# A change to a kernel

A Trainium2 kernel in raw Bass. Each change is traced through the code before it is run; then its result is given, and at the end why.

## The inputs

From the reference program:

~~~python
kernel_name = 'mk_metaformer_d1_conv_nhwc256_r4_6f48cd'
~~~

The reference program's inputs, by name, type and shape:

~~~text
x: float32 [2, 128, 16, 64]
L0_conv_t_norm: float32 [6, 64]
L0_conv_t_Win: float32 [6, 64, 296]
L0_conv_t_cw: float32 [6, 4, 160]
L0_conv_t_cb: float32 [6, 160]
L0_conv_t_dtb: float32 [6, 8]
L0_conv_t_Alog: float32 [6, 8]
L0_conv_t_D: float32 [6, 8]
L0_conv_t_gn: float32 [6, 128]
L0_conv_t_Wout: float32 [6, 128, 64]
L0_conv_b_norm: float32 [6, 64]
L0_conv_b_Win: float32 [6, 64, 296]
L0_conv_b_cw: float32 [6, 4, 160]
L0_conv_b_cb: float32 [6, 160]
L0_conv_b_dtb: float32 [6, 8]
L0_conv_b_Alog: float32 [6, 8]
L0_conv_b_D: float32 [6, 8]
L0_conv_b_gn: float32 [6, 128]
L0_conv_b_Wout: float32 [6, 128, 64]
L0_ffn_gate_w: float32 [64, 16]
L0_ffn_gate_b: float32 [16]
L0_ffn_w1: float32 [16, 64, 128]
L0_ffn_w2: float32 [16, 64, 128]
L0_ffn_w3: float32 [16, 128, 64]
~~~

## The kernel

This version passes the check below. Parts that the changes do not touch are left out, as marked.

~~~python
from contextlib import ExitStack
import concourse.bass as bass
from concourse import mybir
ALU = mybir.AluOpType
ACT = mybir.ActivationFunctionType
AX = mybir.AxisListType
F32 = mybir.dt.float32
BF16 = mybir.dt.bfloat16
P = 128
NBATCH = 2
C = 64
TOK = 2048
NPAIR = TOK // P
NL = 6
DIN = 128
NST = 16
HEADS = 8
HD = DIN // HEADS
DCONV = 4
CONVD = DIN + 2 * NST
PROJ = 2 * DIN + 2 * NST + HEADS
SEQ = (128, 16)
QS = (P // SEQ[0], P // SEQ[1])
BANDS = 16
E = 16
HID = 128
BH = NBATCH * HEADS
PART = 32
NPART = 3
FAR = -30000.0
CK = 512
# ... lines 32 to 38 stand in the diff
W_NA = W_DTB + HEADS
W_ALL = W_NA + HEADS
def build(nc, a, out, n_layers=NL):
    with ExitStack() as ctx:
        def sb(name, shape, dt=F32):
            return ctx.enter_context(nc.sbuf_tensor(name, shape, dt))
        def sem(name):
            return ctx.enter_context(nc.semaphore(name))
        bank = [ctx.enter_context(nc.psum_tensor(f"bank{i}", [P, CK], F32)) for i in range(8)]
        ident = sb("ident", [P, P])
        identb = sb("identb", [P, P], BF16)
        tri = [sb("tri_time", [P, P]), sb("tri_bands", [P, P])]
        mean64 = sb("mean64", [P, P])
        ones3 = sb("ones3", [P, P], BF16)
        head_row = sb("head_row", [P, BH, P], BF16)
# ... lines 54 to 61 stand in the diff
        bcur = [sb(f"bcur{s}", [P, CONVD], BF16) for s in range(2)]
        x_io = [sb("x_time_in", [P, TOK]), sb("x_bands_in", [P, TOK])]
        wide = [(SEQ[s] + DCONV - 1) * QS[s] for s in range(2)]
        h_pad = [sb(f"h_pad{s}", [P, NPAIR, wide[s]]) for s in range(2)]
        slot = [[[sb(f"slot{s}{u}{b}", [P, wide[s]]) for b in range(2)] for u in range(2)] for s in range(2)]
        sq = sb("sq", [P, TOK])
        rstd = sb("rstd", [P, TOK])
        dtv = sb("dtv", [P, NPAIR * BH])
        dta = sb("dta", [P, NPAIR * BH])
        dtl = sb("dtl", [P, NPAIR * BH])
        dt_half = sb("dt_half", [P, NPAIR * BH])
        dta_log = sb("dta_log", [P, NPAIR * BH])
# ... lines 74 to 95 stand in the diff
        s_ld = sem("x_loaded")
        s_wld = sem("weights_loaded")
        s_const = sem("constants_made")
        s_wd = sem("weights_made")
        s_bld = sem("bias_rows_placed")
        s_ln = sem("norm_step")
        s_tp = sem("norm_transposed")
        s_x0 = sem("x0_ready")
# ... lines 104 to 109 left out
        wout_raw = rstd[:, 0:2 * NL * C].rearrange("p (s l n) -> p s l n", s=2, l=NL)
        small = sb("small", [P, 2, NL, 2])
        hd_raw = sb("hd_raw", [P, 2, NL, 2, HEADS])
        cb_raw = sb("cb_raw", [2 * NL * CONVD // 16, 16])
        cb_rest = sb("cb_rest", [2 * NL * CONVD // 16, 16])
        cb_part = sb("cb_part", [2 * NL * CONVD // 16, NPART, 16], BF16)
        CBROWS = NL * CONVD // 16
        names = ("t", "b")
# ... lines 118 to 124 stand in the diff
        s_sq, s_ms, s_lnv, s_rstd, s_h = (sem(n) for n in (
            "squares", "mean_squares", "log_var", "rstd_ready", "h_ready"))
        s_dtp, s_v, s_abs, s_e, s_l, s_dt, s_dta, s_cum = (sem(n) for n in (
            "dt_projected", "dt_biased", "dt_abs", "dt_exp", "dt_log1p", "dt_ready", "dta_ready", "cum_ready"))
        s_hi, s_rest, s_mid, s_lo, s_pt, s_ct = (sem(n) for n in (
# ... lines 130 to 141 stand in the diff
        xq = rstd[:, 0:CK]
        zflat = z_all[:].rearrange("p a b c -> p (a b c)")
        sil = [zflat[:, CK * i:CK * (i + 1)] for i in range(2)]
        hid = [zflat[:, CK * (2 + i):CK * (3 + i)] for i in range(3)]
        gate_w = sb("gate_w", [P, NBATCH, E])
        gate_b = sb("gate_b", [P, E])
        rank = sb("rank", [P, E])
        NT2 = NPAIR * NBATCH
# ... lines 150 to 154 left out
        s_out = sem("out_stored")
        s_ew = sem("expert_weights_loaded")
        s_bt2, s_x1, s_gate, s_mix, s_prob = (sem(n) for n in (
            "conv_transposed", "x1_ready", "gate_ready", "mix_step", "prob_exp"))
        s_xq, s_h12, s_sil, s_hid, s_eo, s_acc = (sem(n) for n in (
# ... lines 160 to 164 left out
        def lhs(s, ap, first):
            return ap[:, QS[s] * first:QS[s] * first + P]
        def x_tokens(s, j, n):
            if s == 0:
                return x_io[0][:].rearrange("p (t v) -> p t v", v=P)[:, bass.ds(j, n), :]
            v = x_io[1][:].rearrange("p (v t q) -> p t v q", v=BANDS, q=QS[1])
            return v[:, bass.ds(j, n), :, :]
        def in_tiles(s, ap):
            if s == 0:
                return ap.rearrange("p (t v) -> p t v", v=P)
            return ap.rearrange("p (t v q) -> p t v q", v=BANDS, q=QS[1])
        block = ctx.enter_context(nc.Block())
        @block.sync
        def _(sp):
# ... lines 179 to 181 left out
            for s, nm in enumerate(names):
                for d in range(2):
                    rows = slice(C * d, C * d + C)
                    sp.dma_start(win_raw[rows, s], a[f"{nm}_Win"].rearrange("l c n -> c l n")).then_inc(s_wld, 16)
                    sp.dma_start(small[rows, s, :, 0:1], a[f"{nm}_norm"].rearrange("l (c o) -> c l o", o=1),
                                 allow_slow_non_contiguous=True).then_inc(s_wld, 16)
                    sp.dma_start(cw_raw[rows, s], a[f"{nm}_cw"][:, d, :].partition_broadcast(C)).then_inc(s_wld, 16)
                    sp.dma_start(cw_raw2[rows, s], a[f"{nm}_cw"][:, 2 + d, :].partition_broadcast(C)).then_inc(s_wld, 16)
                sp.dma_start(small[:, s, :, 1:2], a[f"{nm}_gn"].rearrange("l (c o) -> c l o", o=1),
                                 allow_slow_non_contiguous=True).then_inc(s_wld, 16)
                sp.dma_start(wout_raw[:, s], a[f"{nm}_Wout"].rearrange("l c n -> c l n")).then_inc(s_wld, 16)
                sp.dma_start(hd_raw[:, s, :, 0, :], a[f"{nm}_D"].partition_broadcast(P)).then_inc(s_wld, 16)
                sp.dma_start(hd_raw[:, s, :, 1, :], a[f"{nm}_Alog"].partition_broadcast(P)).then_inc(s_wld, 16)
                sp.dma_start(wall[:, :, s, W_DTB:W_DTB + HEADS], a[f"{nm}_dtb"].partition_broadcast(P)).then_inc(s_wld, 16)
                sp.dma_start(cb_raw[CBROWS * s:CBROWS * (s + 1), :],
                             a[f"{nm}_cb"].rearrange("l n -> (l n)").rearrange("(p f) -> p f", f=16)).then_inc(s_wld, 16)
            sp.wait_ge(s_wd, WD_CB)
            sp.wait_ge(s_const, N_CONST)
            brow = ball[:].rearrange("p s l n -> p (s l n)")
            for r in range(NPART):
                sp.dma_start(brow[r:r + 1, :].rearrange("o (p f) -> o p f", f=16),
                             cb_part[:, r, :]).then_inc(s_bld, 16)
            with sp.Fori(0, n_layers) as layer:
                for s in range(2):
                    g = 2 * layer + s
                    def stage_in(m, u, first):
# ... lines 208 to 214 stand in the diff
                            sp.dma_start(slot[s][u][b][C:P, 0:wide[s] - QS[s]], src[:, QS[s]:wide[s]]).then_inc(s_st[u], 16)
                    sp.wait_ge(s_h, NCK * g + 1)
                    stage_in(0, 0, True)
                    stage_in(0, 1, True)
                    with sp.Fori(1, NPAIR // 2) as m:
                        stage_in(m, 0, False)
                        stage_in(m, 1, False)
            sp.wait_ge(s_x, NPAIR * 2 * n_layers)
            sp.wait_ge(s_y, NPAIR * 2 * n_layers)
            for b in range(2):
                rows = slice(C * b, C * b + C)
                sp.dma_start(w1s[rows], a["w1"].rearrange("e c h -> c e h")).then_inc(s_ew, 16)
                sp.dma_start(w2s[rows], a["w2"].rearrange("e c h -> c e h")).then_inc(s_ew, 16)
                sp.dma_start(gate_w[rows, b, :], a["gate_w"]).then_inc(s_ew, 16)
            sp.dma_start(w3s, a["w3"].rearrange("e h c -> h e c")).then_inc(s_ew, 16)
            sp.dma_start(gate_b[:], a["gate_b"].partition_broadcast(P)).then_inc(s_ew, 16)
            sp.wait_ge(s_acc, N_ACC)
# ... lines 232 to 234 left out
            sp.wait_ge(s_out, 16 * NBATCH)
        @block.gpsimd
        def _(pool):
            made = [0]
            def const(ins):
                made[0] += 1
                ins.then_inc(s_const, 1)
                pool.wait_ge(s_const, made[0])
# ... lines 243 to 266 left out
            blocks = slice(NPART * PART, P)
            v = head_neg[blocks].rearrange("p h (k t) -> p h k t", k=PART)
            const(pool.affine_select(out=v, in_=v, compare_op=ALU.is_ge, fill=FAR, base=0,
                                     pattern=[[0, BH], [1, PART], [0, P // PART]], channel_multiplier=-1))
            const(pool.memset(cum_t[:], 0.0))
            v = cum_t[blocks].rearrange("p h (k t) -> p h k t", k=PART)
            const(pool.affine_select(out=v, in_=v, compare_op=ALU.not_equal, fill=1.0, base=0,
                                     pattern=[[0, NPAIR], [-1, PART], [0, P // PART]], channel_multiplier=1))
# ... lines 275 to 281 stand in the diff
                const(pool.memset(h_pad[s][:], 0.0))
            const(pool.memset(gate_w[:], 0.0))
            const(pool.iota(rank[:], pattern=[[-1, E]], base=E, channel_multiplier=0,
                            allow_small_or_imprecise_dtypes=True))
            assert made[0] == N_CONST
            pool.wait_ge(s_wd, WD_ALL)
            pool.wait_ge(s_bld, 16 * NPART)
            with pool.Fori(0, n_layers) as layer:
                for s in range(2):
                    g = 2 * layer + s
                    pool.wait_ge(s_x, NPAIR * g)
                    pool.tensor_copy(wcur[s][:], wall[:, bass.ds(layer, 1), s, :].rearrange("p l n -> p (l n)")
                                     ).then_inc(s_wcur, 1)
                    pool.tensor_copy(bcur[s][:], ball[:, s, bass.ds(layer, 1), :].rearrange("p l n -> p (l n)")
                                     ).then_inc(s_wcur, 1)
                    pool.wait_ge(s_wcur, 2 * g + 2)
# ... lines 298 to 344 stand in the diff
            pe.wait_ge(s_const, N_CONST)
            def to_features(done, tiles, count):
                for j in range(NPAIR):
                    t = pe.transpose(bank[j // 4][:, P * (j % 4):P * (j % 4) + P], tiles(j), ident[:])
                    if j % 4 == 3:
# ... lines 350 to 352 left out
            with pe.Fori(0, n_layers) as layer:
                for s in range(2):
# ... lines 355 to 361 left out
                    for j in range(NPAIR):
                        if j % 4 == 0:
                            pe.wait_ge(s_h, NCK * g + j // 4 + 1)
                        mm = pe.matmul(bank[4][:, BH * j:BH * (j + 1)], lhs(s, hcols(s, j), DCONV - 1),
                                       w[:, W_DT:W_DT + BH], start=True, stop=True)
                    mm.then_inc(s_dtp, 1)
# ... lines 368 to 371 left out
                    for i in range(2):
                        ptb = bank[6 + i][:].bitcast(BF16)
                        for k in range(NPAIR // 2):
                            t = pe.transpose(ptb[0:NPART * PART, P * k:P * (k + 1)],
                                             parts[:, NPAIR // 2 * i + k].rearrange("p r h -> p (r h)"), identb[:])
                        t.then_inc(s_pt, 1)
                    def project(m, u, first):
# ... lines 379 to 409 stand in the diff
                        n = NPAIR * g + 2 * m + u
                        b, hh = q // 2, q % 2
                        if not first:
                            pe.wait_ge(s_exp, 4 * n + q - 1)
                        o = bank[2 + hh]
                        tile = cum_t[:, bass.ds(2 * m + u, 1), :].rearrange("p o t -> p (o t)")
                        h0 = HEADS * b + 4 * hh
                        pe.matmul(o[:], tile, head_neg[:, h0:h0 + 4, :].rearrange("p h t -> p (h t)"),
                                  start=True, stop=False, skip_group_check=True)
                        for h in range(4):
                            mm = pe.matmul(o[:, P * h:P * (h + 1)], head_row[:, h0 + h, :], tile,
                                           start=False, stop=(h == 3), skip_group_check=True)
# ... lines 422 to 453 stand in the diff
                        pr2 = (m - 1, u)
                        has_next = j is None or j + 1 < NPAIR
                        here = j is None or 0 <= j < NPAIR
                        if has_next:
                            project(*nxt, j is not None and j + 1 < 1)
# ... lines 459 to 465 stand in the diff
                        if has_next:
                            turn_bc(*nxt, j is not None and j + 1 < 1)
                        if here:
                            decays(m, u, 2, False)
# ... lines 470 to 482 stand in the diff
                        step(j // 2, j % 2, j)
            pe.wait_ge(s_x, NPAIR * 2 * n_layers)
            to_features(s_bt2, lambda j: x_io[0][:, P * j:P * j + P], 0)
            pe.wait_ge(s_x1, NCK)
# ... lines 487 to 489 left out
            for j in range(NPAIR):
                if j % 4 == 0:
                    pe.wait_ge(s_x0, NCK + j // 4 + 1)
                mm = pe.matmul(bank[4][:, NBATCH * E * j:NBATCH * E * (j + 1)], x_io[1][:, P * j:P * j + P],
                               gate_w[:].rearrange("p b e -> p (b e)"), start=True, stop=True)
            mm.then_inc(s_gate, 1)
            pe.wait_ge(s_mix, MIX_STEPS)
            with pe.Fori(0, NCK) as q:
                base = NSTEP * q
                def expert_in(i):
# ... lines 500 to 504 left out
                    rows = slice(C * b, C * b + C)
# ... lines 506 to 508 left out
                def expert_out(i):
# ... lines 510 to 513 left out
                    for t in range(4):
                        mm = pe.matmul(bank[6 + i % 2][:, C * t:C * (t + 1)], hid[i % 3][:, P * t:P * (t + 1)],
                                       w3s[:, e, :], start=True, stop=True)
                    mm.then_inc(s_eo, 1)
# ... lines 518 to 524 left out
        def _(act):
            def norm_scalar(k, eps):
                act.wait_ge(s_ln, LN_STEPS * k + 3)
                act.activation(x_io[1][:], sq[:], ACT.Square).then_inc(s_ln, 1)
                act.wait_ge(s_ln, LN_STEPS * k + 5)
                act.activation(stat2[:], stat2[:], ACT.Ln, bias=eps[:], scale=1.0 / C).then_inc(s_ln, 1)
                act.wait_ge(s_ln, LN_STEPS * k + 6)
                act.activation(stat2[:], stat2[:], ACT.Exp, scale=-0.5).then_inc(s_ln, 1)
            act.wait_ge(s_const, N_CONST)
# ... lines 534 to 536 left out
            with act.Fori(0, n_layers) as layer:
                for s in range(2):
                    g = 2 * layer + s
                    act.wait_ge(s_x0, NCK)
                    act.wait_ge(s_x, NPAIR * g)
                    for c in range(NCK):
                        act.activation(in_tiles(s, sq[:, CK * c:CK * (c + 1)]), x_tokens(s, 4 * c, 4),
                                       ACT.Square).then_inc(s_sq, 1)
                    for c in range(NCK):
                        act.wait_ge(s_ms, NCK * g + c + 1)
                        act.activation(rstd[:, CK * c:CK * (c + 1)], bank[c][:], ACT.Ln,
                                       bias=eps6[:]).then_inc(s_lnv, 1)
                    for c in range(NCK):
                        act.wait_ge(s_lnv, NCK * g + c + 1)
                        r = rstd[:, CK * c:CK * (c + 1)]
                        act.activation(r, r, ACT.Exp, scale=-0.5).then_inc(s_rstd, 1)
# ... lines 553 to 555 left out
                    act.activation(dta[:], dta[:], ACT.Exp, scale=-1.0).then_inc(s_e, 1)
                    act.wait_ge(s_e, g + 1)
                    act.activation(dtl[:], dta[:], ACT.Ln, bias=1.0).then_inc(s_l, 1)
                    act.wait_ge(s_cum, g + 1)
                    act.activation(parts[:, :, 0, 0:BH],
                                   bank[5][:, 0:NPAIR * BH].rearrange("p (j k) -> p j k", k=BH),
                                   ACT.Copy).then_inc(s_hi, 1)
                    act.wait_ge(s_pt, 2 * g + 1)
                    act.activation(cum_t[0:NPART * PART, 0:NPAIR // 2, :].rearrange("p j t -> p (j t)"),
                                   bank[6][:].bitcast(BF16)[0:NPART * PART, :], ACT.Copy).then_inc(s_ct, 1)
                    def tanh(m, u, first):
# ... lines 567 to 580 stand in the diff
                        if not first:
# ... lines 582 to 601 stand in the diff
                        pr2 = (m - 1, u)
                        has_next = j is None or j + 1 < NPAIR
                        here = j is None or 0 <= j < NPAIR
# ... lines 605 to 611 stand in the diff
                        if has_next:
                            copy_bc(*nxt)
                        if here:
# ... lines 615 to 624 stand in the diff
                        step(j // 2, j % 2, j)
            norm_scalar(1, eps5)
            act.wait_ge(s_mix, 3)
            act.activation(prob, prob, ACT.Exp).then_inc(s_prob, 1)
            act.wait_ge(s_x0, 2 * NCK)
            act.wait_ge(s_mix, MIX_STEPS)
            with act.Fori(0, NCK) as q:
                base = NSTEP * q
                act.wait_ge(s_acc, base)
                act.activation(xq, x_io[1][:, bass.ds(CK * q, CK)], ACT.Copy).then_inc(s_xq, 1)
                for i in range(NSTEP):
# ... lines 636 to 638 left out
                    act.activation(sil[i % 2], bank[2 * (i % 3)][:], ACT.Silu).then_inc(s_sil, 1)
        @block.vector
        def _(dve):
# ... lines 642 to 646 left out
            def norm_vector(k):
                dve.tensor_reduce(stat[:], xi, AX.X, ALU.add).then_inc(s_ln, 1)
                dve.wait_ge(s_ln, LN_STEPS * k + 1)
                dve.tensor_scalar(stat[:], stat[:], 1.0 / C, None, ALU.mult).then_inc(s_ln, 1)
                dve.wait_ge(s_ln, LN_STEPS * k + 2)
                dve.tensor_tensor(tm, xi, spread(stat[:], C), ALU.subtract).then_inc(s_ln, 1)
                dve.wait_ge(s_ln, LN_STEPS * k + 4)
                dve.tensor_reduce(stat2[:], sq2, AX.X, ALU.add).then_inc(s_ln, 1)
                dve.wait_ge(s_ln, LN_STEPS * k + 7)
                dve.tensor_tensor(tm, tm, spread(stat2[:], C), ALU.mult).then_inc(s_ln, 1)
            def from_banks(k, dst):
                for c in range(NCK):
                    dve.wait_ge(s_tp, NCK * k + c + 1)
                    dve.tensor_copy(dst[:, CK * c:CK * (c + 1)], bank[c][:]).then_inc(s_x0, 1)
            dve.wait_ge(s_const, N_CONST)
            dve.wait_ge(s_wld, 16 * N_WDMA)
            made = [0]
            def link(ins):
                made[0] += 1
                ins.then_inc(s_wd, 1)
# ... lines 667 to 695 left out
            dve.wait_ge(s_ld, 16 * NBATCH)
            norm_vector(0)
            from_banks(0, x_io[0])
            with dve.Fori(0, n_layers) as layer:
                for s in range(2):
                    g = 2 * layer + s
                    w = wcur[s]
                    for c in range(NCK):
# ... lines 704 to 707 left out
                        dve.tensor_tensor(h, x_tokens(s, 4 * c, 4), in_tiles(s, rstd[:, CK * c:CK * (c + 1)]),
                                          ALU.mult).then_inc(s_h, 1)
# ... lines 710 to 716 left out
                    dve.tensor_tensor(heads(dtv), heads(bank[4]), per_head(W_DTB), ALU.add).then_inc(s_v, 1)
                    dve.wait_ge(s_l, g + 1)
                    dve.scalar_tensor_tensor(out=dtl[:], in0=dtv[:], scalar=0.0, in1=dtl[:], op0=ALU.max,
                                             op1=ALU.add).then_inc(s_dt, 1)
                    dve.wait_ge(s_dt, 2 * g + 1)
                    dve.tensor_tensor(heads(dta_log), heads(dtl), per_head(W_NA), ALU.mult).then_inc(s_dta, 1)
                    dve.tensor_scalar(dt_half[:], dtl[:], 0.5, None, ALU.mult).then_inc(s_dt, 1)
# ... lines 724 to 726 left out
                    dve.tensor_tensor(r3, cum, parts[:, :, 0, 0:BH], ALU.subtract).then_inc(s_rest, 1)
                    dve.wait_ge(s_rest, g + 1)
                    dve.tensor_copy(parts[:, :, 1, 0:BH], r3).then_inc(s_mid, 1)
                    dve.wait_ge(s_mid, g + 1)
                    dve.tensor_tensor(parts[:, :, 2, 0:BH], r3, parts[:, :, 1, 0:BH], ALU.subtract).then_inc(s_lo, 1)
                    dve.wait_ge(s_pt, 2 * g + 2)
                    dve.tensor_copy(cum_t[0:NPART * PART, NPAIR // 2:, :].rearrange("p j t -> p (j t)"),
                                    bank[7][:].bitcast(BF16)[0:NPART * PART, :]).then_inc(s_ct, 1)
                    def gates(m, u, first):
# ... lines 736 to 756 stand in the diff
                    def weigh(m, u, q):
                        n, b, hh = NPAIR * g + 2 * m + u, q // 2, q % 2
                        dve.wait_ge(s_exp, 4 * n + q + 1)
                        if q == 0:
                            dve.wait_ge(s_gm, n + 1)
                        e = em[u][:, b, 4 * hh:4 * hh + 4, :]
                        dve.scalar_tensor_tensor(out=e, in0=e, scalar=1.0,
                                                 in1=gm[u][:, b:b + 1, :].to_broadcast([P, 4, P]),
                                                 op0=ALU.min, op1=ALU.mult).then_inc(s_m, 1)
# ... lines 766 to 788 stand in the diff
                        has_next = j is None or j + 1 < NPAIR
                        here = j is None or 0 <= j < NPAIR
                        if has_next:
                            gates(*nxt, j is not None and j + 1 < 2)
                        if j is None or 1 <= j <= NPAIR:
                            gate_y(*prv, j is not None and j - 1 < 2)
                        if here:
                            for q in range(4):
                                weigh(m, u, q)
# ... lines 798 to 807 stand in the diff
                        step(j // 2, j % 2, j)
            for c in range(NCK):
                dve.wait_ge(s_bt2, c + 1)
                v = x_in[:].rearrange("p j b c -> p (j b c)")[:, CK * c:CK * (c + 1)]
                dve.tensor_tensor(v, bank[c][:], v, ALU.add).then_inc(s_x1, 1)
            dve.wait_ge(s_x1, NCK)
            norm_vector(1)
            from_banks(1, x_io[1])
            made2 = [0]
            def mixed(ins):
                made2[0] += 1
                ins.then_inc(s_mix, 1)
# ... lines 820 to 848 left out
            with dve.Fori(0, NCK) as q:
                base = NSTEP * q
                def hidden(i):
# ... lines 852 to 854 left out
                    dve.tensor_tensor(hid[i % 3], sil[i % 2], bank[2 * (i % 3) + 1][:], ALU.mult).then_inc(s_hid, 1)
                def accumulate(i):
# ... lines 857 to 860 left out
                    for t in range(4):
                        v = x_in[:, bass.ds(4 * q + t, 1), b, :].rearrange("p o c -> p (o c)")
                        ins = dve.scalar_tensor_tensor(
# ... lines 864 to 866 left out
                    ins.then_inc(s_acc, 1)
# ... lines 868 to 891 left out
~~~

## The check

Each version is built for the chip and then run in the instruction-level simulator with its race detector on. The run must end, and the outputs must be finite and agree with the reference within bounds. A version can fail by a data race, a semaphore race, a deadlock, NaN or inf, wrong values, a read of memory that it has not written, or a refusal by the build. The simulator fills memory that was never written with NaN and refuses most reads of bytes that still belong to an earlier tile.

## Change 1, to the kernel above

~~~diff
--- before.py
+++ after.py
@@ -32,7 +32,8 @@
 NCK = TOK // CK
 W_C0 = 0
 W_C1 = W_C0 + CONVD
-W_DT = W_C1 + CONVD + DIN
+W_Z = W_C1 + CONVD
+W_DT = W_Z + DIN
 W_OUT = W_DT + BH
 W_D = W_OUT + C
 W_DTB = W_D + DIN
@@ -54,8 +55,8 @@
         head_neg = sb("head_neg", [P, BH, P], BF16)
         eps6 = sb("eps6", [P, 1])
         eps5 = sb("eps5", [P, 1])
-        eps2 = sb("eps2", [P, NBATCH])
-        mhalf = sb("mhalf", [P, NBATCH])
+        mhalf = sb("mhalf", [P, P])
+        ones64 = sb("ones64", [P, C])
         wall = sb("wall", [P, NL, 2, W_ALL])
         ball = sb("ball", [P, 2, NL, CONVD], BF16)
         wcur = [sb(f"wcur{s}", [P, W_ALL]) for s in range(2)]
@@ -74,22 +75,21 @@
         rest = sb("rest", [P, NPAIR * BH])
         parts = sb("parts", [P, NPAIR, NPART, PART], BF16)
         cum_t = sb("cum_t", [P, NPAIR, P], BF16)
-        th = sb("th", [P, NBATCH, CONVD + DIN])
+        th = sb("th", [P, NBATCH, CONVD])
+        thz = sb("thz", [P, NBATCH, P])
         xbc = [sb(f"xbc{u}", [P, NBATCH, CONVD]) for u in range(2)]
-        z_all = sb("z_all", [P, NPAIR, NBATCH, DIN])
-        bct = [sb(f"bct{u}", [NST, NBATCH, 2, P]) for u in range(2)]
+        z_all = sb("z_all", [P, NPAIR, NBATCH, P])
+        bt = [sb(f"bt{u}", [2 * PART, P]) for u in range(2)]
+        ct = [sb(f"ct{u}", [2 * PART, P]) for u in range(2)]
         gm = [sb(f"gm{u}", [P, NBATCH, P]) for u in range(2)]
         em = [sb(f"em{u}", [P, NBATCH, HEADS, P]) for u in range(2)]
-        xdt = [sb(f"xdt{u}", [P, NBATCH, DIN]) for u in range(2)]
+        xdt = [sb(f"xdt{u}", [P, NBATCH, HEADS // 2, 2, 2 * HD]) for u in range(2)]
         xd = [sb(f"xd{u}", [P, NBATCH, DIN]) for u in range(2)]
-        yd = sb("yd", [P, NBATCH, DIN])
-        yg = [sb(f"yg{u}", [P, NBATCH, DIN]) for u in range(2)]
-        ysq = sb("ysq", [P, DIN])
-        ss = [sb(f"ss{u}", [P, NBATCH]) for u in range(2)]
-        var = sb("var", [P, NBATCH])
-        rr = sb("rr", [P, NBATCH])
-        yr = [sb(f"yr{u}", [P, NBATCH, DIN]) for u in range(2)]
-        yt = sb("yt", [P, NBATCH, P])
+        yg = [sb(f"yg{u}", [P, NBATCH, P]) for u in range(2)]
+        ysq = [sb(f"ysq{u}", [P, NBATCH, P]) for u in range(2)]
+        var = [sb(f"var{u}", [P, P]) for u in range(2)]
+        rr = [sb(f"rr{u}", [P, P]) for u in range(2)]
+        on = [sb(f"on{u}", [P, P]) for u in range(2)]
         x_in = sb("x_in", [P, NPAIR, NBATCH, C])
         stat = sb("stat", [P, NPAIR * NBATCH])
         stat2 = sb("stat2", [P, NPAIR * NBATCH])
@@ -118,7 +118,7 @@
         N_WDMA = 28
         WD_CB = 4
         WD_ALL = 34
-        N_CONST = 49
+        N_CONST = 51
         LN_STEPS = 8
         MIX_STEPS = 24
         s_ea = sem("exp_a_log")
@@ -130,12 +130,13 @@
             "cum_hi", "cum_rest", "cum_mid", "cum_lo", "parts_transposed", "cum_t_ready"))
         s_wcur = sem("current_weights")
         s_st = [sem("slot0_staged"), sem("slot1_staged")]
-        s_proj, s_th, s_xbc, s_z, s_bt, s_btc, s_g, s_gm = (sem(n) for n in (
-            "projected", "tanh_done", "xbc_ready", "z_ready", "bc_transposed", "bc_copied", "g_ready", "gm_ready"))
-        s_seg, s_exp, s_m, s_xdt, s_xd, s_y, s_yd, s_yg = (sem(n) for n in (
-            "seg_ready", "exp_done", "m_ready", "xdt_ready", "xd_ready", "y_ready", "y_plus_d", "y_gated"))
-        s_ss, s_var, s_rr, s_yr, s_yt, s_ytc, s_o, s_x = (sem(n) for n in (
-            "ss_ready", "var_ready", "r_ready", "y_normed", "y_transposed", "yt_copied", "o_ready", "x_updated"))
+        s_proj, s_zp, s_th, s_thz, s_xbc, s_z, s_bt, s_btc, s_g, s_gm = (sem(n) for n in (
+            "projected", "z_projected", "tanh_done", "tanh_z_done", "xbc_ready", "z_ready", "bc_transposed",
+            "bc_copied", "g_ready", "gm_ready"))
+        s_seg, s_exp, s_m, s_xdt, s_xd, s_y, s_yg = (sem(n) for n in (
+            "seg_ready", "exp_done", "m_ready", "xdt_ready", "xd_ready", "y_ready", "y_gated"))
+        s_ysq, s_o, s_ss, s_var, s_rr, s_on, s_x = (sem(n) for n in (
+            "y_squared", "o_ready", "ss_ready", "var_ready", "r_ready", "o_normed", "x_updated"))
         w1s = em[0][:].rearrange("p a b c -> p (a b c)").rearrange("p (e h) -> p e h", e=E)
         w2s = em[1][:].rearrange("p a b c -> p (a b c)").rearrange("p (e h) -> p e h", e=E)
         w3s = h_pad[0][:].rearrange("p j v -> p (j v)")[:, 0:E * C].rearrange("p (e c) -> p e c", e=E)
@@ -208,7 +209,7 @@
                         j = 2 * m + u
                         if not first:
                             sp.wait_ge(s_h, NCK * (g + 1))
-                            sp.wait_ge(s_proj, NPAIR * g + j - 1)
+                            sp.wait_ge(s_zp, NPAIR * g + j - 1)
                         for b in range(2):
                             src = hcols(s, j)[C * b:C * b + C, :]
                             sp.dma_start(slot[s][u][b][0:C, :], src).then_inc(s_st[u], 16)
@@ -275,7 +276,9 @@
             const(pool.memset(eps6[:], 1e-6))
             const(pool.memset(eps5[:], 1e-5))
             const(pool.memset(mhalf[:], -0.5))
-            const(pool.memset(eps2[:], 1e-6))
+            const(pool.memset(ones64[:], 1.0))
+            for u in range(2):
+                const(pool.memset(xdt[u][:], 0.0))
             const(pool.memset(ball[:], 0.0))
             const(pool.memset(parts[:], 0.0))
             for s in range(2):
@@ -298,47 +301,50 @@
                     pool.wait_ge(s_dt, 2 * g + 2)
                     def x_dt(m, u, first):
                         j, n = 2 * m + u, NPAIR * g + 2 * m + u
-                        pool.wait_ge(s_xbc, 2 * n + 2)
+                        pool.wait_ge(s_xbc, n + 1)
                         if not first:
                             pool.wait_ge(s_y, n - 1)
-                        xs = xbc[u][:, :, 0:DIN]
+                        for b in range(NBATCH):
+                            for r in range(2):
+                                ins = pool.tensor_tensor(
+                                    out=xdt[u][:, b, :, r, HD * r:HD * (r + 1)],
+                                    in0=xbc[u][:, b, 0:DIN].rearrange("p (k r d) -> p k r d", r=2, d=HD)[:, :, r, :],
+                                    in1=dt_half[:, bass.ds(BH * j, BH)].rearrange(
+                                        "p (b k r) -> p b k r", b=NBATCH, r=2)[:, b, :, r:r + 1]
+                                        .to_broadcast([P, HEADS // 2, HD]),
+                                    op=ALU.mult)
+                        ins.then_inc(s_xdt, 1)
                         pool.tensor_tensor(
-                            out=xdt[u][:].rearrange("p b (h d) -> p b h d", h=HEADS),
-                            in0=xs.rearrange("p b (h d) -> p b h d", h=HEADS),
-                            in1=dt_half[:, bass.ds(BH * j, BH)].rearrange("p (b h o) -> p b h o", b=NBATCH, o=1)
-                                .to_broadcast([P, NBATCH, HEADS, HD]),
-                            op=ALU.mult).then_inc(s_xdt, 1)
-                        if not first:
-                            pool.wait_ge(s_yd, n - 1)
-                        pool.tensor_tensor(
-                            out=xd[u][:], in0=xs,
+                            out=xd[u][:], in0=xbc[u][:, :, 0:DIN],
                             in1=wcur[s][:, W_D:W_D + DIN].rearrange("p (o d) -> p o d", o=1)
                                 .to_broadcast([P, NBATCH, DIN]),
                             op=ALU.mult).then_inc(s_xd, 1)
                     def norm(m, u, first):
-                        n = NPAIR * g + 2 * m + u
-                        pool.wait_ge(s_ss, 2 * n + 2)
-                        pool.tensor_tensor(out=var[:], in0=ss[u][:], in1=eps2[:], op=ALU.add).then_inc(s_var, 1)
+                        n, j = NPAIR * g + 2 * m + u, 2 * m + u
                         pool.wait_ge(s_var, n + 1)
-                        pool.tensor_tensor(out=rr[:], in0=var[:], in1=mhalf[:], op=ALU.pow).then_inc(s_rr, 1)
-                        pool.wait_ge(s_rr, n + 1)
-                        if not first:
-                            pool.wait_ge(s_yt, n - 1)
-                        pool.tensor_tensor(
-                            out=yr[u][:], in0=yg[u][:],
-                            in1=rr[:].rearrange("p (b o) -> p b o", o=1).to_broadcast([P, NBATCH, DIN]),
-                            op=ALU.mult).then_inc(s_yr, 1)
+                        if not first:
+                            pool.wait_ge(s_on, n - 1)
+                        pool.tensor_tensor(out=rr[u][:], in0=var[u][:], in1=mhalf[:], op=ALU.pow).then_inc(s_rr, 1)
+                    def add_x(m, u):
+                        n, j = NPAIR * g + 2 * m + u, 2 * m + u
+                        pool.wait_ge(s_on, n + 1)
+                        o = x_io[1 - s][:].rearrange("p (t v) -> p t v", v=P)[:, bass.ds(j, 1), :]
+                        if s == 1:
+                            o = o.rearrange("p t (q v) -> p t v q", v=SEQ[1])
+                        pool.tensor_tensor(out=o, in0=in_tiles(s, on[u][:]), in1=x_tokens(s, j, 1),
+                                           op=ALU.add).then_inc(s_x, 1)
                     def step(m, u, j=None):
                         if j is None or j + 1 < NPAIR:
                             x_dt(m + (u + 1) // 2, (u + 1) % 2, j is not None and j + 1 < 2)
-                        if j is None or j >= 1:
-                            norm(m + (u - 1) // 2, (u - 1) % 2, j is not None and j - 1 < 2)
-                    for j in range(-1, 2):
+                        if j is None or j >= 2:
+                            norm(m - 1, u, j is not None and j - 2 < 2)
+                            add_x(m - 1, u)
+                    for j in range(-1, 4):
                         step(j // 2, j % 2, j)
-                    with pool.Fori(1, NPAIR // 2 - 1) as m:
+                    with pool.Fori(2, NPAIR // 2 - 1) as m:
                         step(m, 0)
                         step(m, 1)
-                    for j in range(NPAIR - 2, NPAIR + 1):
+                    for j in range(NPAIR - 2, NPAIR + 2):
                         step(j // 2, j % 2, j)
         @block.tensor
         def _(pe):
@@ -379,31 +385,39 @@
                         n = NPAIR * g + 2 * m + u
                         pe.wait_ge(s_st[u], 64 * ((NPAIR // 2) * g + m + 1))
                         if not first:
+                            pe.wait_ge(s_xbc, n)
+                        for b in range(2):
+                            src = slot[s][u][b][:]
+                            o = bank[0][:, CONVD * b:CONVD * (b + 1)]
+                            pe.matmul(o, ones3[:], bcur[s][:], start=True, stop=False, skip_group_check=True)
+                            pe.matmul(o, lhs(s, src, 0), w[:, W_C0:W_C0 + CONVD], start=False,
+                                      stop=False, skip_group_check=True)
+                            mm = pe.matmul(o, lhs(s, src, 2), w[:, W_C1:W_C1 + CONVD],
+                                           start=False, stop=True, skip_group_check=True)
+                        mm.then_inc(s_proj, 1)
+                        if not first:
                             pe.wait_ge(s_z, n)
                         for b in range(2):
-                            src = slot[s][u][b][:]
-                            o = bank[b]
-                            pe.matmul(o[:, 0:CONVD], ones3[:], bcur[s][:], start=True, stop=False,
-                                      skip_group_check=True)
-                            pe.matmul(o[:, 0:CONVD], lhs(s, src, 0), w[:, W_C0:W_C0 + CONVD], start=False,
-                                      stop=False, skip_group_check=True)
-                            mm = pe.matmul(o[:, 0:CONVD + DIN], lhs(s, src, 2), w[:, W_C1:W_C1 + CONVD + DIN],
-                                           start=False, stop=True, skip_group_check=True)
-                        mm.then_inc(s_proj, 1)
+                            mm = pe.matmul(bank[1][:, P * b:P * (b + 1)], w[C:P, W_Z:W_Z + DIN],
+                                           lhs(s, slot[s][u][b][C:P], 2), start=True, stop=True)
+                        mm.then_inc(s_zp, 1)
                     def turn_bc(m, u, first):
                         n = NPAIR * g + 2 * m + u
-                        pe.wait_ge(s_xbc, 2 * n + 2)
+                        pe.wait_ge(s_xbc, n + 1)
                         if not first:
                             pe.wait_ge(s_gm, n)
-                        for b in range(2):
-                            for k in range(2):
-                                t = pe.transpose(bank[4][0:NST, (2 * b + k) * P:(2 * b + k + 1) * P],
-                                                 xbc[u][:, b, DIN + NST * k:DIN + NST * (k + 1)], ident[:])
+                        for k in range(2):
+                            for b in range(2):
+                                row = PART * (2 * k + b)
+                                t = pe.matmul(bank[4][row:row + NST, 0:P],
+                                              xbc[u][:, b, DIN + NST * k:DIN + NST * (k + 1)], ident[:],
+                                              start=True, stop=True)
                         t.then_inc(s_bt, 1)
                     def b_dot_c(m, u):
-                        pe.wait_ge(s_btc, NPAIR * g + 2 * m + u + 1)
+                        pe.wait_ge(s_btc, 2 * (NPAIR * g + 2 * m + u) + 2)
                         for b in range(2):
-                            mm = pe.matmul(bank[4][:, P * b:P * (b + 1)], bct[u][:, b, 0, :], bct[u][:, b, 1, :],
+                            rows = slice(PART * b, PART * b + NST)
+                            mm = pe.matmul(bank[4][:, P * (1 + b):P * (2 + b)], bt[u][rows, :], ct[u][rows, :],
                                            start=True, stop=True)
                         mm.then_inc(s_g, 1)
                     def decays(m, u, q, first):
@@ -422,32 +436,35 @@
                         mm.then_inc(s_seg, 1)
                     def mix_states(m, u, first):
                         n = NPAIR * g + 2 * m + u
-                        pe.wait_ge(s_m, 4 * n + 4)
-                        pe.wait_ge(s_xdt, n + 1)
-                        if not first:
-                            pe.wait_ge(s_yd, n)
+                        pe.wait_ge(s_xd, n + 1)
+                        if not first:
+                            pe.wait_ge(s_yg, n)
                         for b in range(2):
-                            for h in range(HEADS):
-                                mm = pe.matmul(bank[5][:, DIN * b + HD * h:DIN * b + HD * (h + 1)], em[u][:, b, h, :],
-                                               xdt[u][:, b, HD * h:HD * (h + 1)], start=True, stop=True)
+                            pe.matmul(bank[5][:, P * b:P * (b + 1)], xd[u][:, b, :], ident[:], start=True,
+                                      stop=False, skip_group_check=True)
+                            pe.wait_ge(s_m, 4 * n + 2 * b + 2)
+                            for r in range(2):
+                                for k in range(HEADS // 2):
+                                    mm = pe.matmul(bank[5][PART * k:PART * (k + 1), P * b:P * (b + 1)],
+                                                   xdt[u][:, b, k, r, :], em[u][:, b, 2 * k + r, :],
+                                                   start=False, stop=(r == 1), skip_group_check=True)
                         mm.then_inc(s_y, 1)
-                    def turn_y(m, u, first):
-                        n = NPAIR * g + 2 * m + u
-                        pe.wait_ge(s_yr, n + 1)
-                        if not first:
-                            pe.wait_ge(s_ytc, n)
-                        for b in range(2):
-                            t = pe.transpose(bank[6][:, P * b:P * (b + 1)], yr[u][:, b, :], ident[:])
-                        t.then_inc(s_yt, 1)
                     def project_out(m, u, first):
                         n = NPAIR * g + 2 * m + u
-                        pe.wait_ge(s_ytc, n + 1)
-                        if not first:
-                            pe.wait_ge(s_x, n)
+                        pe.wait_ge(s_yg, n + 1)
+                        if not first:
+                            pe.wait_ge(s_on, n)
                         for b in range(2):
-                            mm = pe.matmul(bank[7][C * b:C * (b + 1), 0:P], w[:, W_OUT:W_OUT + C], yt[:, b, :],
+                            mm = pe.matmul(bank[6][C * b:C * (b + 1), 0:P], w[:, W_OUT:W_OUT + C], yg[u][:, b, :],
                                            start=True, stop=True)
                         mm.then_inc(s_o, 1)
+                        pe.wait_ge(s_ysq, n + 1)
+                        if not first:
+                            pe.wait_ge(s_var, n)
+                        for b in range(2):
+                            mm = pe.matmul(bank[7][C * b:C * (b + 1), 0:P], ones64[:], ysq[u][:, b, :],
+                                           start=True, stop=True)
+                        mm.then_inc(s_ss, 1)
                     def step(m, u, j=None):
                         nxt = (m + (u + 1) // 2, (u + 1) % 2)
                         prv = (m + (u - 1) // 2, (u - 1) % 2)
@@ -459,7 +476,7 @@
                         if j is None or 1 <= j <= NPAIR:
                             mix_states(*prv, j is not None and j - 1 < 1)
                         if j is None or j >= 2:
-                            turn_y(*pr2, j is not None and j - 2 < 1)
+                            project_out(*pr2, j is not None and j - 2 < 1)
                         if here:
                             decays(m, u, 0, j == 0)
                             decays(m, u, 1, j == 0)
@@ -470,13 +487,11 @@
                             decays(m, u, 3, False)
                         if has_next:
                             b_dot_c(*nxt)
-                        if j is None or j >= 2:
-                            project_out(*pr2, j is not None and j - 2 < 1)
                     step(-1, 1, -1)
                     pe.wait_ge(s_ct, 2 * (g + 1))
-                    for j in range(2):
+                    for j in range(4):
                         step(j // 2, j % 2, j)
-                    with pe.Fori(1, NPAIR // 2 - 1) as m:
+                    with pe.Fori(2, NPAIR // 2 - 1) as m:
                         step(m, 0)
                         step(m, 1)
                     for j in range(NPAIR - 2, NPAIR + 2):
@@ -567,14 +582,18 @@
                         n = NPAIR * g + 2 * m + u
                         act.wait_ge(s_proj, n + 1)
                         if not first:
+                            act.wait_ge(s_xbc, n)
+                        act.activation(th[:].rearrange("p b c -> p (b c)"), bank[0][:, 0:NBATCH * CONVD], ACT.Tanh,
+                                       scale=0.5).then_inc(s_th, 1)
+                        act.wait_ge(s_zp, n + 1)
+                        if not first:
                             act.wait_ge(s_z, n)
-                        for b in range(2):
-                            act.activation(th[:, b, :], bank[b][:, 0:CONVD + DIN], ACT.Tanh,
-                                           scale=0.5).then_inc(s_th, 1)
+                        act.activation(thz[:].rearrange("p b c -> p (b c)"), bank[1][:, 0:NBATCH * P], ACT.Tanh,
+                                       scale=0.5).then_inc(s_thz, 1)
                     def copy_bc(m, u):
                         act.wait_ge(s_bt, NPAIR * g + 2 * m + u + 1)
-                        act.activation(bct[u][:].rearrange("p b k t -> p (b k t)"), bank[4][0:NST, :],
-                                       ACT.Copy).then_inc(s_btc, 1)
+                        act.activation(bt[u][:], bank[4][0:2 * PART, 0:P], ACT.Copy).then_inc(s_btc, 1)
+                        act.activation(ct[u][:], bank[4][2 * PART:P, 0:P], ACT.Copy).then_inc(s_btc, 1)
                     def exps(m, u, q, first):
                         n = NPAIR * g + 2 * m + u
                         act.wait_ge(s_seg, 4 * n + q + 1)
@@ -582,20 +601,18 @@
                             act.wait_ge(s_y, n - 1)
                         act.activation(em[u][:, q // 2, 4 * (q % 2):4 * (q % 2) + 4, :].rearrange("p h t -> p (h t)"),
                                        bank[2 + q % 2][:], ACT.Exp).then_inc(s_exp, 1)
-                    def squares(m, u):
+                    def squares(m, u, first):
                         n = NPAIR * g + 2 * m + u
                         act.wait_ge(s_yg, n + 1)
-                        for b in range(2):
-                            act.wait_ge(s_ss, 2 * n + b)
-                            act.activation(ysq[:], yg[u][:, b, :], ACT.Square, scale=0.5 * DIN ** -0.5,
-                                           accum_out=ss[u][:, b:b + 1]).then_inc(s_ss, 1)
-                    def copy_yt(m, u, first):
+                        if not first:
+                            act.wait_ge(s_ss, n - 1)
+                        act.activation(ysq[u][:], yg[u][:], ACT.Square, scale=0.5 * DIN ** -0.5).then_inc(s_ysq, 1)
+                    def add_eps(m, u, first):
                         n = NPAIR * g + 2 * m + u
-                        act.wait_ge(s_yt, n + 1)
-                        if not first:
-                            act.wait_ge(s_o, n)
-                        act.activation(yt[:].rearrange("p b t -> p (b t)"), bank[6][:, 0:2 * P],
-                                       ACT.Copy).then_inc(s_ytc, 1)
+                        act.wait_ge(s_ss, n + 1)
+                        if not first:
+                            act.wait_ge(s_rr, n - 1)
+                        act.activation(var[u][:], bank[7][:, 0:P], ACT.Identity, bias=eps6[:]).then_inc(s_var, 1)
                     def step(m, u, j=None):
                         nxt = (m + (u + 1) // 2, (u + 1) % 2)
                         prv = (m + (u - 1) // 2, (u - 1) % 2)
@@ -605,7 +622,7 @@
                         if has_next:
                             tanh(*nxt, j is not None and j + 1 < 1)
                         if j is None or j >= 2:
-                            copy_yt(*pr2, j is not None and j - 2 < 1)
+                            add_eps(*pr2, j is not None and j - 2 < 2)
                         if here:
                             exps(m, u, 0, j is not None and j < 2)
                             exps(m, u, 1, j is not None and j < 2)
@@ -615,10 +632,10 @@
                             exps(m, u, 2, j is not None and j < 2)
                             exps(m, u, 3, j is not None and j < 2)
                         if j is None or 1 <= j <= NPAIR:
-                            squares(*prv)
-                    for j in range(-1, 2):
+                            squares(*prv, j is not None and j - 1 < 2)
+                    for j in range(-1, 4):
                         step(j // 2, j % 2, j)
-                    with act.Fori(1, NPAIR // 2 - 1) as m:
+                    with act.Fori(2, NPAIR // 2 - 1) as m:
                         step(m, 0)
                         step(m, 1)
                     for j in range(NPAIR - 2, NPAIR + 2):
@@ -736,21 +753,19 @@
                         n, j = NPAIR * g + 2 * m + u, 2 * m + u
                         if not first:
                             dve.wait_ge(s_xd, n - 1)
-                        for b in range(2):
-                            dve.wait_ge(s_th, 2 * n + b + 1)
-                            dve.scalar_tensor_tensor(out=xbc[u][:, b, :], in0=th[:, b, 0:CONVD], scalar=1.0,
-                                                     in1=bank[b][:, 0:CONVD], op0=ALU.add, op1=ALU.mult
-                                                     ).then_inc(s_xbc, 1)
-                        for b in range(2):
-                            ins = dve.scalar_tensor_tensor(
-                                out=z_all[:, bass.ds(j, 1), b, :].rearrange("p o d -> p (o d)"),
-                                in0=th[:, b, CONVD:], scalar=1.0, in1=bank[b][:, CONVD:CONVD + DIN],
-                                op0=ALU.add, op1=ALU.mult)
-                            if b == 1:
-                                ins.then_inc(s_z, 1)
+                        dve.wait_ge(s_th, n + 1)
+                        dve.scalar_tensor_tensor(
+                            out=xbc[u][:].rearrange("p b c -> p (b c)"), in0=th[:].rearrange("p b c -> p (b c)"),
+                            scalar=1.0, in1=bank[0][:, 0:NBATCH * CONVD], op0=ALU.add, op1=ALU.mult
+                            ).then_inc(s_xbc, 1)
+                        dve.wait_ge(s_thz, n + 1)
+                        dve.scalar_tensor_tensor(
+                            out=z_all[:, bass.ds(j, 1), :, :].rearrange("p o b t -> p (o b t)"),
+                            in0=thz[:].rearrange("p b t -> p (b t)"), scalar=1.0, in1=bank[1][:, 0:NBATCH * P],
+                            op0=ALU.add, op1=ALU.mult).then_inc(s_z, 1)
                     def mask(m, u):
                         dve.wait_ge(s_g, NPAIR * g + 2 * m + u + 1)
-                        dve.scalar_tensor_tensor(out=gm[u][:], in0=bank[4][:, 0:2 * P].rearrange("p (b t) -> p b t", b=2),
+                        dve.scalar_tensor_tensor(out=gm[u][:], in0=bank[4][:, P:3 * P].rearrange("p (b t) -> p b t", b=2),
                                                  scalar=0.25,
                                                  in1=tri[s][:].rearrange("p (o t) -> p o t", o=1).to_broadcast([P, 2, P]),
                                                  op0=ALU.mult, op1=ALU.mult).then_inc(s_gm, 1)
@@ -766,23 +781,19 @@
                     def gate_y(m, u, first):
                         n, j = NPAIR * g + 2 * m + u, 2 * m + u
                         dve.wait_ge(s_y, n + 1)
-                        dve.wait_ge(s_xd, n + 1)
-                        dve.tensor_tensor(yd[:], bank[5][:, 0:2 * DIN].rearrange("p (b d) -> p b d", b=2), xd[u][:],
-                                          ALU.add).then_inc(s_yd, 1)
-                        dve.wait_ge(s_yd, n + 1)
                         dve.wait_ge(s_z, n + 1)
                         if not first:
-                            dve.wait_ge(s_yr, n - 1)
-                        dve.tensor_tensor(yg[u][:], yd[:], z_all[:, bass.ds(j, 1), :, :].rearrange("p o b d -> p (o b) d"),
+                            dve.wait_ge(s_ss, n - 1)
+                        dve.tensor_tensor(yg[u][:], bank[5][:, 0:2 * P].rearrange("p (b t) -> p b t", b=2),
+                                          z_all[:, bass.ds(j, 1), :, :].rearrange("p o b t -> p (o b) t"),
                                           ALU.mult).then_inc(s_yg, 1)
-                    def add_x(m, u):
-                        n, j = NPAIR * g + 2 * m + u, 2 * m + u
+                    def norm_out(m, u, first):
+                        n = NPAIR * g + 2 * m + u
                         dve.wait_ge(s_o, n + 1)
-                        o = x_io[1 - s][:].rearrange("p (t v) -> p t v", v=P)[:, bass.ds(j, 1), :]
-                        if s == 1:
-                            o = o.rearrange("p t (q v) -> p t v q", v=SEQ[1])
-                        d = in_tiles(s, bank[7][:, 0:P])
-                        dve.tensor_tensor(o, d, x_tokens(s, j, 1), ALU.add).then_inc(s_x, 1)
+                        dve.wait_ge(s_rr, n + 1)
+                        if not first:
+                            dve.wait_ge(s_x, n - 1)
+                        dve.tensor_tensor(on[u][:], bank[6][:, 0:P], rr[u][:], ALU.mult).then_inc(s_on, 1)
                     def step(m, u, j=None):
                         nxt = (m + (u + 1) // 2, (u + 1) % 2)
                         prv = (m + (u - 1) // 2, (u - 1) % 2)
@@ -798,10 +809,10 @@
                         if has_next:
                             mask(*nxt)
                         if j is None or j >= 2:
-                            add_x(m - 1, u)
-                    for j in range(-1, 2):
+                            norm_out(m - 1, u, j is not None and j - 2 < 2)
+                    for j in range(-1, 4):
                         step(j // 2, j % 2, j)
-                    with dve.Fori(1, NPAIR // 2 - 1) as m:
+                    with dve.Fori(2, NPAIR // 2 - 1) as m:
                         step(m, 0)
                         step(m, 1)
                     for j in range(NPAIR - 2, NPAIR + 2):
~~~

### Trace

1. Hunks in order.
- Constants: `W_Z` is named, and `W_DT` keeps its value (2·160+128 = 448).
- Buffers: `eps2` goes, `mhalf` grows to [P,P], `ones64` is new. `bct` becomes `bt`/`ct`, `xdt` is zero-padded to 32 columns per head pair, and `yd`, `yr`, `yt`, `ss` go. `thz`, `on` and per-slot `ysq`, `var`, `rr` arrive.
- `N_CONST` 49 to 51, and the semaphore lists.
- SP: waits `s_zp` instead of `s_proj`.
- Pool: new memsets; `x_dt` in four pieces, `norm` on [P,P], `add_x` moved here.
- PE: conv into bank 0, z into bank 1, `turn_bc` and `b_dot_c` in bank 4, y transposed in bank 5, output in bank 6, sum of squares in bank 7.
- ACT: `tanh` split, two copies in `copy_bc`, `squares`, `add_eps`.
- DVE: `gates`, `mask`, `gate_y`, `norm_out`. On Pool, PE, ACT and DVE the peels run to j=3 and the loops start at 2.

2. Constants. Minus `eps2`, plus `ones64`, plus two `xdt` memsets: 49−1+1+2 = 51, which matches. Space: gains are 504+256+2048 (`xdt`)+1536+1016+1016+1024. Losses are 8+2048 (`bct` to `bt`/`ct`)+1024+16+2048+1024. The growth is about 1.2 KiB; the full total cannot be formed.

3. Loop coverage. Peel j=−1..3, `Fori(2, 7)` gives j=4..13, the tail gives 14..17 (PE runs −1 separately). Pool `norm(m - 1, u)` covers items 0..15, and so does `norm_out`.

4. Does the z matmul use the right rows? `slot[..][C:P]` holds columns `QS:wide`, so offset 2 reads shift 3, the current token. It ends at 2·QS+128 = wide−QS, exactly the staged width. K=64 sits at partition 64 on both operands. The z weights in rows 0:C lie in left-out lines; a projection of one token needs only the rows C:P.

5. Bank 0: b takes columns 160b..160b+160, 320 in all. The second `start=True` clears bits of a finished group, so nothing is lost. Rewriting waits `s_xbc ≥ n`. DVE had waited `s_th`, so both readers of item n−1 are finished. Bank 1 is closed by `pe.wait_ge(s_z, n)`. SP's `s_zp ≥ NPAIR*g + j - 1` covers both reads of the slot two items back.

6. `x_dt`: `out` is [P,4,16], `in0` [P,4,16], `in1` [P,4,1] broadcast. PE no longer waits `s_xdt`; it waits `s_xd ≥ n+1`, set by the next Pool instruction. Is `xdt` then complete? The Trainium skill's GPSIMD page says an instruction completes only when all eight cores are done, and the tensor engine page calls GPSIMD strict FIFO per Q7. Each core finishes its share of the four pieces before its share of `xd`, so the wait covers them. Reuse of both buffers is held by `pool.wait_ge(s_y, n - 1)`.

7. `mix_states`: `xd.T` starts bank 5 for b over 128 partitions. Then 32-row pieces accumulate at partitions 32k, heads 2k and 2k+1 filling halves 0:16 and 16:32, with the other half zero from the memset. For b=1 the clear comes after b=0 has finished. `s_m ≥ 4n+2b+2` is exactly the two weighs of that b. Different column tiles hold disjoint quadrants, and the stationary operand always spans all 128 rows.

8. `turn_bc` puts B at partitions 0 and 32, C at 64 and 96, 16 rows each. `copy_bc` reads rows 16..31 and 48..63 as well. Were these ever written? The dt matmuls filled `bank[4][:, 0:256]` on all 128 partitions earlier in the phase. The bytes are finite and stale, and `b_dot_c` reads only `PART*b : PART*b+NST`.

9. `b_dot_c`, each trip:
`rows = slice(PART * b, PART * b + NST)`, output `bank[4][:, P * (1 + b):P * (2 + b)]`.
For b=0 both operands start at SBUF partition 0, K=16, row tile 0. For b=1 they start at 32, row tile 32. Both write all 128 partitions of bank 4, columns 128..255 and 256..383. Before the change both used `bct[u]` at partition 0, one row tile.
Does anything order them? The only wait is `s_btc ≥ 2n+2`, ahead of both; nothing stands between. The skill's tensor engine page says matmuls on distinct row groups run concurrently. Its PSUM page says different row tiles may not access one bank at the same time, that software must synchronise them, and that such writes of one tiling mode into one bank × quadrant raise a collision. N=128 here, well past the width at which the error was measured. Queue order and completion order do not separate two writes that overlap while streaming. This stays open as an unordered pair, first met for item 0 of layer 0.

10. Are there other row-tile pairs? The z matmuls use row tile 64 twice into bank 1, one row tile. `ones64` and `W_OUT` use K=128. Only `b_dot_c` mixes row tiles in a bank.

11. Output chain. `project_out` waits `s_yg`, `s_on`, `s_ysq`, `s_var`. `add_eps` waits `s_ss` and, for the slot, `s_rr ≥ n-1`; `rr` waits `s_on ≥ n-1`; `on` waits `s_x ≥ n-1`. `yg` reuse waits `s_ss ≥ n-1`, which follows both its matmul read and, through `s_ysq`, the ACT read. The scales are the old ones: rr depends only on batch and token, so it commutes with the output projection.

12. Is there a cycle at a middle step j? PE `project_out(j-2)` needs `s_ysq` of j−2 from ACT's step j−1, after DVE's `gate_y` of step j−1, after PE's `mix_states` of step j−1. ACT `add_eps(j-2)` comes before `exps(j)`, and PE issues `project_out` before `decays(j)`. Pool `x_dt(j+1)` needs y of j−1 from PE step j, whose `s_xd` came from Pool step j−2. Every edge points backwards.

13. `add_x` on Pool: all operands are SBUF. The x buffers pass to ACT, PE and `wcur` through `s_x`; the DVE wait on `rstd` is in left-out lines. Its old reads of `x_io[1-s]` precede `s_on`.

14. Weighing: counts, values and waits close everywhere except step 9. That pair occurs on every item, and the stated rule leaves it unordered. The forecast is a PSUM bank conflict in `b_dot_c`. The doubt is whether the detector treats two matmuls of one queue as concurrent; if it does not, no other fault was found.

Verdict before the run: it fails with a data race (chance of passing: 46 in 100).

### Result

The version failed with a data race.

~~~text
PsumBankConflict: PSUM bank conflict (core 0): PE WRITE(bank4) and the earlier PE WRITE(bank4) both use PSUM bank 4, partitions 0-31, and nothing orders them: the earlier instruction is PE instruction #66 and engine PE is only synchronized with PE instructions through #65. PSUM collision: two Tensor Engine matmuls from different row tiles (stationary operands at SBUF partitions 0 and 32, tiling mode 32x128) write the same PSUM bank quadrant (partitions 0-127 and 0-127) without ordering. The PE array runs different row tiles of one tiling mode concurrently; on trn2 this is NRT error 1004 (PSUM_COLLISION) at 4 or more fp32 columns per matmul and silently wrong sums at 1-2 columns.
Prior Instruction I-1083 :  PE Matmult wait:S[bc_copied]>=R[PE_tmp_1080] out=[dt.float32@bank4_set+128:[[512, 128], [1, 128]]] in=[dt.float32@ct0_set:[[128, 16], [1, 128]], dt.float32@bt0_set:[[128, 16], [1, 128]]] start_tensor_calc=True stop_tensor_calc=True tile_size=(32, 128) tile_position=(0, 0) 
Current Instruction I-1084 :  PE Matmult out=[dt.float32@bank4_set+256:[[512, 128], [1, 128]]] in=[dt.float32@ct0_set+4096:[[128, 16], [1, 128]], dt.float32@bt0_set+4096:[[128, 16], [1, 128]]] start_tensor_calc=True stop_tensor_calc=True tile_size=(32, 128) tile_position=(32, 0)  update:S[g_ready]++1
~~~

## Trying a fix

Step 9 found it: PE #66 (I-1083, `bt0`/`ct0` at partition 0) and I-1084 (partition 32) write `bank4` columns 128 and 256 from different row tiles. The second write needs a wait on the first one's completion, without moving either operand or bank.

~~~diff
--- before.py
+++ after.py
@@ -415,10 +415,13 @@
                         t.then_inc(s_bt, 1)
                     def b_dot_c(m, u):
-                        pe.wait_ge(s_btc, 2 * (NPAIR * g + 2 * m + u) + 2)
+                        n = NPAIR * g + 2 * m + u
+                        pe.wait_ge(s_btc, 2 * n + 2)
                         for b in range(2):
+                            if b == 1:
+                                pe.wait_ge(s_g, 2 * n + 1)
                             rows = slice(PART * b, PART * b + NST)
                             mm = pe.matmul(bank[4][:, P * (1 + b):P * (2 + b)], bt[u][rows, :], ct[u][rows, :],
                                            start=True, stop=True)
-                        mm.then_inc(s_g, 1)
+                            mm.then_inc(s_g, 1)
                     def decays(m, u, q, first):
                         n = NPAIR * g + 2 * m + u
@@ -765,5 +768,5 @@
                             op0=ALU.add, op1=ALU.mult).then_inc(s_z, 1)
                     def mask(m, u):
-                        dve.wait_ge(s_g, NPAIR * g + 2 * m + u + 1)
+                        dve.wait_ge(s_g, 2 * (NPAIR * g + 2 * m + u) + 2)
                         dve.scalar_tensor_tensor(out=gm[u][:], in0=bank[4][:, P:3 * P].rearrange("p (b t) -> p b t", b=2),
                                                  scalar=0.25,
~~~

Each item now raises `s_g` twice. PE waits for `2 * n + 1` before the second matmul, and `mask` waits for `2 * n + 2`, so both products are complete there. The next item's `turn_bc` waits for `s_gm`, which keeps later increments behind that DVE wait. The new PE wait depends only on an earlier PE matmul, so it adds no cycle. The remaining risk is a later fault that the first stop hid. Chance of passing: 83 in 100.

The patched version passed the check.

The run confirms that no error remains in the simulator; the patched version was not run on a chip. The patch cures the fault: the second write waits until the first is complete, and `mask` counts both. It gives up the overlap of the two row tiles. The forecast's "The next item's `turn_bc` waits for `s_gm`" fails for the first item of each phase, which skips that wait; there `turn_bc`'s wait for `s_xbc`, which DVE raises after its earlier `mask` waits, puts the new increments behind them.

## Why change 1 failed

The deciding rule stands in the Trainium skill's PSUM page: different row tiles may not write one bank at the same time, and software must separate them. Queue order and disjoint columns do not. Before the change both products read `bct[u]` from partition 0, so they shared one row tile.

A chip would likely report it too: the page measured error 1004 at four or more fp32 columns, and here there are 128. This kernel was not run on one.

The trace in hindsight. The forecast was right, and step 9 decided it; its "item 0 of layer 0" is likely, since the message names only `ct0`/`bt0`.

Step 12 is false in "Every edge points backwards": Pool's `x_dt(j+1)` and PE's `mix_states` of j−1 both sit in step j, and `add_eps(j-2)` waits on PE's same step. No cycle follows.

Step 10, "Only `b_dot_c` mixes row tiles in a bank", is unproven: `expert_in` slices `rows = slice(C * b, C * b + C)` and its matmuls are left out. Steps 4 and 13 also lean on left-out lines. Step 1's "zero-padded to 32 columns per head pair" is wrong: `xdt` has shape `[P, NBATCH, HEADS // 2, 2, 2 * HD]`, which is 32 columns per head and 64 per pair; step 2 counts its bytes correctly.

The message settles step 14's doubt about matmuls of one queue. The patched version's pass supports steps 6 to 8 and 11 in the simulator only, and showed no second fault.

To carry over. When a change moves small-K matmul operands of one tiling mode to different start partitions (0 and 32 here), check that their outputs go to different PSUM banks (the message's test is the same bank quadrant) or that a wait or an explicit drain separates them, because program order on the Tensor Engine and disjoint columns do not.
